# A change to a kernel

A Trainium2 kernel in Tile. Each change is traced through the code before it is run; then its result is given, and at the end why.

## The inputs

From the reference program:

~~~python
kernel_name = 'mk_recurrent_d2_jaxref_r8_7eacc9'
~~~

The reference program's inputs, by name, type and shape:

~~~text
L0_attn_x: float32 [4, 512, 128]
L0_attn_Wq: float32 [128, 128]
L0_attn_Wk: float32 [128, 128]
L0_attn_Wv: float32 [128, 128]
L0_attn_Wo: float32 [128, 128]
L0_attn_bo: float32 [128]
L0_attn_wk_comp: float32 [16]
L0_attn_wv_comp: float32 [16]
L0_attn_pe: float32 [16, 128]
L0_attn_Wg: float32 [128, 3]
L0_attn_bg: float32 [3]
L0_ffn_W1: float32 [8, 128, 512]
L0_ffn_b1: float32 [8, 512]
L0_ffn_W2: float32 [8, 512, 128]
L0_ffn_b2: float32 [8, 128]
L0_ffn_Wr: float32 [128, 8]
L0_ffn_br: float32 [8]
L1_attn_ln_w: float32 [128]
L1_attn_ln_b: float32 [128]
L1_attn_W_qkv: float32 [128, 384]
L1_attn_b_qkv: float32 [384]
L1_attn_W_proj: float32 [128, 128]
L1_attn_b_proj: float32 [128]
L1_ffn_gate_w: float32 [128, 8]
L1_ffn_gate_b: float32 [8]
L1_ffn_w1: float32 [8, 128, 512]
L1_ffn_b1: float32 [8, 512]
L1_ffn_w2: float32 [8, 512, 128]
L1_ffn_b2: float32 [8, 128]
~~~

## The kernel

This version passes the check below. Parts that the changes do not touch are left out, as marked.

~~~python
from contextlib import ExitStack
import numpy as np
import concourse.bacc as bacc
import concourse.bass as bass
import concourse.tile as tile
from concourse import mybir
from concourse.bass_types import dram_disjoint_views
from concourse.bass_utils import run_bass_kernel_spmd
F32 = mybir.dt.float32
I32 = mybir.dt.int32
F16 = mybir.dt.float16
F32R = mybir.dt.float32r
AF = mybir.ActivationFunctionType
ALU = mybir.AluOpType
AX = mybir.AxisListType
P = 128
B, S, D = 4, 512, 128
NT = S // P
H, HD = 16, 8
E, FF = 8, 512
NF = FF // P
NC = B * NT
QB = 32
NJ = S // QB
CB = 16
NB = S // CB
SB, TOPK, WIN = 8, 2, 32
NW = HD + 1
SCALE = float(1.0 / np.sqrt(HD))
EPS = 1e-5
NEG = -1e30
LOW, HIGH = 1e-30, 1e25
V_LNW, V_LNB, V_HM, V_QB, V_KB, V_WV, V_TOK, V_HK, V_HS, V_E0, V_CP, V_END = np.cumsum(
    [0, 1, 1, 4, 1, 1, 1, NT, 4, 8, 2 * NT, 1]
).tolist()
R_WK, R_BG, R_GB, R_D32, R_D8, R_A8, R_PI, R_VB, R_BO, R_BP, R_K16, R_TRI, R_I128, R_END = np.cumsum(
    [0, CB, 3 + E, E, NB, E, E, SB, D, D, D, NC, E * E, P]
).tolist()
W_1, W_2, W_B1, W_B2, W_END = np.cumsum([0, FF, FF, NF, D]).tolist()
T_SU, T_ONE, T_WM, T_QI, T_CW, T_END = np.cumsum([0, P, P, 2 * QB, S, NT * NB]).tolist()
# ... lines 41 to 52 stand in the diff
    shape[axis] = n
    return a.to_broadcast(shape)
def together(*steps):
    at = {g: 0.0 for g in steps}
    while at:
        g = min(at, key=at.get)
        try:
# ... lines 60 to 65 stand in the diff
        yield start + (end - start) * at
class Kernel:
    def __init__(self, tc, a):
        self.tc, self.nc, self.a = tc, tc.nc, a
    def tmp(self, name):
        return self.pool.tile([P, S], F32, tag="tmp", bufs=4, name=name)
    def tmp_wide(self, name):
        return self.shared("kx", 2, 4 * S, name)
    def shared(self, tag, bufs, n, name):
        return self.pool.tile([P, n], F32, tag=tag, bufs=bufs, name=name)
    def layernorm(self, src, dst, pool, tag, twice=None):
        nc = self.nc
        k = 1 if twice is None else 3
        st = pool.tile([P, NT, 6], F32, tag="ln_st", name=f"st_{tag}")
        mv = pool.tile([P, NT, 2], F32, tag="ln_mv", name=f"mv_{tag}")
        ve = pool.tile([P, k, NT], F32, tag="ln_ve", name=f"ve_{tag}")
        rs = pool.tile([P, k, NT], F32, tag="ln_rs", name=f"rs_{tag}")
        for t in range(NT):
            nc.vector.bn_stats(st[:, t, :], src[:, t, :])
        for t in range(NT):
            nc.vector.bn_aggr(mv[:, t, :], st[:, t, :])
        nc.vector.tensor_scalar_add(ve[:, 0, :], mv[:, :, 1], EPS)
        if k == 3:
            nc.vector.scalar_tensor_tensor(
                ve[:, 1:3, :], bc(ve[:, 0, :], 1, 2), EPS, bc(mv[:, :, 1], 1, 2), ALU.mult, ALU.add
            )
        def scaled(eng, to, r):
            for t in range(NT):
                eng.tensor_scalar(
                    to[:, t, :], src[:, t, :], mv[:, t, 0:1], rs[:, r, t : t + 1],
                    ALU.subtract, ALU.mult,
                )
        if k == 3:
            nc.gpsimd.tensor_tensor(rs[:, 2], ve[:, 2], self.powers[:, 0], ALU.pow)
            scaled(nc.vector, twice, 2)
            nc.gpsimd.tensor_tensor(rs[:, 0:2], ve[:, 0:2], self.powers, ALU.pow)
            scaled(nc.gpsimd, dst, 0)
        else:
            nc.gpsimd.tensor_tensor(rs[:, 0], ve[:, 0], self.powers[:, 0], ALU.pow)
            scaled(nc.vector, dst, 0)
        if k == 3:
            nc.vector.tensor_tensor(rs[:, 0, :], rs[:, 0, :], rs[:, 1, :], ALU.mult)
        return rs[:, 0, :]
    def normed(self, b):
# ... lines 110 to 114 left out
        nc.scalar.copy(xT, self.transposed(xn, f"a{b}"))
        self.xn[b] = xn
        return xT
    def store(self, layer, b, rows):
        self.nc.sync.dma_start(
            self.xs[layer][b * S : (b + 1) * S, :].rearrange("(t p) d -> p t d", p=P), rows
        )
    def transposed(self, src, tag):
        ps = self.mm(f"tr_{tag}")
        for t in range(NT):
            self.nc.tensor.transpose(ps[:, t * P : (t + 1) * P], src[:, t, 0:D], self.ident)
        return ps
    def mm(self, name):
        return self.psum.tile([P, 512], F32, tag="mm", name=name, bufs=2)
    def top2(self, sc, pool, tag):
        nc = self.nc
        d8 = bc(self.row(R_D8, E), 1, NC)
        out, cur = [], sc
        for r in range(2):
            m = pool.tile([P, NC], F32, tag=f"t2_m{r}", name=f"t2m{r}_{tag}")
            nc.vector.tensor_reduce(m, cur, AX.X, ALU.max)
            eq = pool.tile([P, NC, E], F32, tag="t2_eq", name=f"t2eq{r}_{tag}")
            nc.vector.tensor_tensor(eq, cur, bc(m, 2, E), ALU.is_equal)
            nc.vector.tensor_tensor(eq, eq, d8, ALU.mult)
            d = pool.tile([P, NC], F32, tag=f"t2_d{r}", name=f"t2d{r}_{tag}")
            nc.vector.tensor_reduce(d, eq, AX.X, ALU.max)
            oh = pool.tile([P, NC, E], F32, tag=f"t2_oh{r}", name=f"t2oh{r}_{tag}")
            nc.vector.tensor_tensor(oh, d8, bc(d, 2, E), ALU.is_equal)
            out.append((m, oh))
            if r == 0:
                nxt = pool.tile([P, NC, E], F32, tag="t2_nx", name=f"t2nx_{tag}")
                nc.vector.scalar_tensor_tensor(nxt, oh, NEG, cur, ALU.mult, ALU.add)
                cur = nxt
        return out
    def row(self, at, n):
        return self.rows[:, at : at + n]
    def vec(self, at):
        return self.vecs[:, at : at + 1]
    def dispatch(self, chosen, layer, pool):
        nc, n = self.nc, len(chosen)
        ntiles = self.ntiles[layer]
        t = lambda shape, name, dt=F32: pool.tile(shape, dt, tag=f"d_{name}", name=f"d{layer}_{name}")
        oh = chosen[0]
        if n == 2:
# ... lines 159 to 164 stand in the diff
                ps[:, k * NC * E : (k + 1) * NC * E],
                self.cst[:, at : at + P],
                flat,
                start=True,
                stop=True,
            )
        cur, nxt = self.run
        half = NC // 2
        nc.vector.tensor_copy(
            cur[:, half:, :], ps[:, NC * E : 2 * NC * E].rearrange("p (c e) -> p c e", e=E)
        )
        step = 1
        while step < NC:
            nc.vector.tensor_tensor(
                nxt[:, half:, :], cur[:, half:, :], cur[:, half - step : half + NC - step, :], ALU.add
            )
            cur, nxt = nxt, cur
            step *= 2
        slot = t([P, NC, E], "slot")
        nc.vector.tensor_tensor(
            slot,
            ps[:, 0 : NC * E].rearrange("p (c e) -> p c e", e=E),
            cur[:, half - 1 : half + NC - 1, :],
            ALU.add,
        )
        over = t([P, NC, E], "pick").rearrange("p c e -> p (c e)").rearrange("p (e c) -> p e c", e=E)
        nc.vector.tensor_tensor(
            over, bc(cur[:, half + NC - 1, :], 2, NC), bc(self.row(R_K16, NC), 1, E), ALU.is_gt
        )
        nt = t([P, E], "nt")
        nc.vector.tensor_reduce(nt, over, AX.X, ALU.add)
        tri = t([P, E, E], "tri")
        nc.vector.tensor_tensor(
            tri, bc(nt, 1, E), self.row(R_TRI, E * E).rearrange("p (a b) -> p a b", b=E), ALU.mult
        )
        first = t([P, E], "first")
        nc.vector.tensor_reduce(first, tri, AX.X, ALU.add)
        nc.vector.scalar_tensor_tensor(slot, bc(first, 1, NC), float(P), slot, ALU.mult, ALU.add)
        at = t([P, n, NC], "at")
        for k, c in enumerate(chosen):
            pick = t([P, NC, E], "pick")
            nc.vector.tensor_tensor(pick, c, slot, ALU.mult)
            nc.vector.tensor_reduce(at[:, k, :], pick, AX.X, ALU.add)
        nc.vector.tensor_tensor(nt, first, nt, ALU.add)
        past = t([P, self.ntiles[0], E], "past")[:, 0:ntiles, :]
        nc.vector.tensor_tensor(
            past, bc(self.row(R_I128, ntiles), 2, E), bc(nt, 1, ntiles), ALU.is_ge
        )
        own = t([P, ntiles], f"own{layer}")
        nc.vector.tensor_reduce(own, past, AX.X, ALU.add)
        nc.vector.tensor_scalar_min(own, own, float(E - 1))
        owni = t([P, ntiles], f"owni{layer}", I32)
        nc.vector.tensor_copy(owni, own)
        ati = t([P, 3, n, NC], f"ati{layer}", I32)
        nc.vector.tensor_copy(ati[:, 0], at)
        nc.vector.tensor_scalar(ati[:, 1], ati[:, 0], P - 1, None, ALU.bitwise_and)
        nc.vector.tensor_scalar(ati[:, 2], ati[:, 0], 7, None, ALU.arith_shift_right)
        lohi = t([P, 2, n * NC], f"lohi{layer}")
        nc.vector.tensor_copy(lohi, ati[:, 1:3].rearrange("p a k c -> p a (k c)"))
        hot = self.tmp_wide(f"hot{layer}")[:, 0 : n * NC * ntiles]
        hot = hot.rearrange("p (c i) -> p c i", i=ntiles)
        nc.vector.tensor_tensor(
            hot, bc(self.row(R_I128, ntiles), 1, n * NC), bc(lohi[:, 1], 2, ntiles), ALU.is_equal
        )
        half = self.shared("p1", 4, 2 * S, f"half{layer}").bitcast(F16)
        tiles = half[:, 0 : n * NC * ntiles].rearrange("p (c i) -> p c i", i=ntiles)
        places = []
        for c in range(0, n * NC, 8):
            if c % 16 == 0:
                two = self.shared("p1", 4, 2 * S, f"place{layer}_{c}").bitcast(F16)
                two = two.rearrange("p (c i) -> p c i", i=P)
            place = two[:, c % 16 : c % 16 + 8]
            nc.vector.tensor_tensor(
                place, bc(self.row(R_I128, P), 1, 8), bc(lohi[:, 0, c : c + 8], 2, P), ALU.is_equal
            )
            places.append(place)
            if c == 0:
# ... lines 242 to 247 stand in the diff
                inv, places[c // 8][:, c % 8], tiles[:, c], start=(c == 0), stop=(c == n * NC - 1)
            )
        got = t([P, 3, ntiles], f"got{layer}")
        nc.vector.tensor_copy(got[:, 0], inv)
        nc.vector.scalar_tensor_tensor(
            got[:, 2], got[:, 0], 0.0, self.unused[layer], ALU.is_equal, ALU.mult
        )
        if n == 2:
            nc.vector.tensor_scalar(
                got[:, 1], got[:, 0], -0.5, float(B * S), ALU.is_lt, ALU.mult
            )
            nc.vector.tensor_tensor(got[:, 2], got[:, 2], got[:, 1], ALU.add)
            nc.vector.scalar_tensor_tensor(
                got[:, 0], got[:, 0], -1.0, got[:, 0], ALU.mult, ALU.max
            )
        nc.vector.scalar_tensor_tensor(got[:, 2], got[:, 0], -1.0, got[:, 2], ALU.add, ALU.add)
        nc.vector.tensor_scalar(got[:, 1], got[:, 0], -1.0, 0.0, ALU.add, ALU.max)
        where = t([P, 2, ntiles], f"where{layer}", I32)
        nc.vector.tensor_copy(where, got[:, 1:3])
        return where[:, 0], where[:, 1], owni
    def experts(self, way, layer, pool):
        nc = self.nc
        source, to, owni = way
        w, xs = self.a[f"w{layer}"], self.xs[layer]
        ntiles = self.ntiles[layer]
        views = dram_disjoint_views(self.ys[layer], ntiles)
        got, rows = {}, {}
        def load(i):
            wt = pool.tile([P, W_END], F32, tag="wt", name=f"wt{layer}_{i}", bufs=4)
            e = nc.sync.value_load(owni[0:1, i : i + 1], min_val=0, max_val=E - 1)
            nc.sync.dma_start(wt, w[bass.ds(e, 1)].rearrange("o p n -> p (o n)"))
            got[i]["w"] = wt
        def fetch(i):
            if i % 4 == 0:
                rows[i // 4] = pool.tile(
                    [P, 4, D], F32, tag="xr", name=f"xr{layer}_{i}", bufs=2
                )
            nc.gpsimd.indirect_dma_start(
                out=rows[i // 4][:, i % 4, :],
                out_offset=None,
                in_=xs,
                in_offset=bass.IndirectOffsetOnAxis(ap=source[:, i : i + 1], axis=0),
            )
        def turn(i):
            n = min(4, ntiles - i)
            x = rows.pop(i // 4)
# ... lines 294 to 297 left out
            nc.scalar.copy(xt[:, 0 : n * P], ps[:, 0 : n * P])
# ... lines 299 to 316 left out
        def second(i):
            g = got.pop(i)
# ... lines 319 to 329 left out
            nc.gpsimd.indirect_dma_start(
                out=views[i],
                out_offset=bass.IndirectOffsetOnAxis(ap=to[:, i : i + 1], axis=0),
# ... lines 333 to 343 left out
        turn(0)
        yield 0.0
        for i in range(ntiles):
# ... lines 347 to 352 left out
            if i % 4 == 3 and i + 1 < ntiles:
                turn(i + 1)
# ... lines 355 to 359 left out
    def picked(self, k, b, layer):
        y = self.rows_of(f"yg{layer}_{b}_{k}")
        at = k * B * S + b * S
        self.nc.sync.dma_start(
            y, self.ys[layer][at : at + S, :].rearrange("(t p) d -> p t d", p=P)
        )
        return y
    def rows_of(self, name):
        return self.pool.tile([P, NT, D], F32, tag="yg", name=name, bufs=4)
# ... lines 369 to 376 left out
    def logits(self, b, xT, w, n, bias, dst, by=None):
# ... lines 378 to 383 left out
        to = dst[:, b * NT : (b + 1) * NT, :]
        ps = ps[:, : NT * n].rearrange("p (t k) -> p t k", t=NT)
        if by is not None:
            nc.vector.tensor_tensor(to, ps, bc(by, 2, n), ALU.mult)
            ps = to
        nc.vector.tensor_tensor(to, ps, bc(bias, 1, NT), ALU.add)
    def gates0(self, lg, pool):
        nc = self.nc
        g = pool.tile([P, NC, 3], F32, tag="gate", name="gate")
# ... lines 393 to 414 left out
    def setup0(self, pool):
# ... lines 416 to 429 left out
        for k in range(2):
            for to, n, mask in ((self.vw, NJ * 4, V_HK), (self.vc, 4, V_HK), (self.vs, 2, V_HS)):
# ... lines 432 to 435 left out
                to.append(t)
# ... lines 437 to 446 left out
    def ahead0(self, b, xT, pool, got):
# ... lines 448 to 468 left out
        nc.scalar.copy(v.rearrange("p t d -> p (t d)"), ps)
# ... lines 470 to 542 left out
        pick = self.tmp(f"pick_{b}").rearrange("p (r t n) -> p r t n", r=TOPK, t=SB)
        for r in range(TOPK):
# ... lines 545 to 558 left out
            nc.vector.tensor_tensor(
                pick[:, r],
# ... lines 561 to 566 left out
        nc.vector.tensor_reduce(sk.rearrange("p (r t) -> p r t", r=TOPK), pick, AX.X, ALU.add)
# ... lines 568 to 580 left out
        first = pool.tile([P, 1], F32, tag="first", name=f"first_{b}")
        nc.vector.tensor_reduce(first, n16, AX.X, ALU.min)
        nc.vector.tensor_scalar(
            none[:, :, 1], self.vecs[:, V_TOK : V_TOK + NT], first, None, ALU.is_lt
# ... lines 585 to 607 left out
    def attn0(self, b, a, gates, pool):
# ... lines 609 to 677 left out
        for half in range(2):
# ... lines 679 to 721 left out
                bc(a["none"][:, 2 * half : 2 * half + 2, :], 3, H),
                ALU.add,
            )
            nc.vector.tensor_copy(rd[:, :, 2 * H :], num[:, :, 2 * H :, HD])
            nc.vector.reciprocal(rd, rd)
            w = pool.tile([P, 2, 3 * H], F32, tag="w0", name=f"w0_{b}_{half}")
            at = b * NT + 2 * half
            nc.vector.tensor_tensor(
                w.rearrange("p i (k h) -> p i k h", k=3),
                rd.rearrange("p i (k h) -> p i k h", k=3),
                bc(gates[:, at : at + 2, :], 3, H),
                ALU.mult,
            )
            o = pool.tile([P, 2, 3 * H, HD], F32, tag="o0", name=f"o0_{b}_{half}")
            nc.vector.tensor_tensor(o, num[:, :, :, 0:HD], bc(w, 3, HD), ALU.mult)
            o = o.rearrange("p i (k h) d -> p i k (h d)", k=3)
            to = ao[:, 2 * half : 2 * half + 2, :]
            nc.vector.tensor_tensor(to, o[:, :, 0], o[:, :, 1], ALU.add)
            nc.vector.tensor_tensor(to, to, o[:, :, 2], ALU.add)
            yield 0.6 + 0.2 * half
        aT = self.tmp(f"aoT_{b}")
        nc.scalar.copy(aT, self.transposed(ao, f"ao{b}"))
        self.project(aT, self.wa[:, A_O : A_O + D], bc(self.row(R_BO, D), 1, NT), b, 0)
        yield 1.0
    def project(self, aT, w, plus, b, layer):
        nc = self.nc
        ps = self.mm(f"so{layer}_{b}")
        for t in range(NT):
            nc.tensor.matmul(
                ps[:, t * D : (t + 1) * D], aT[:, t * P : (t + 1) * P], w, start=True, stop=True
            )
        s = self.pre.tile([P, NT, D], F32, tag=f"s{b}", name=f"s{layer}_{b}")
        nc.vector.tensor_tensor(s, ps.rearrange("p (t d) -> p t d", t=NT), plus, ALU.add)
        self.s[b] = s
    def layer0(self):
        nc, pool = self.nc, self.pool
        lg = pool.tile([P, NC, 3 + E], F32, tag="lg", name="lg0")
        xT, got = {}, {}
        for b in range(B):
            xT[b] = self.normed(b)
            self.logits(
                b, xT[b], self.wa[:, A_G : A_G + 3 + E], 3 + E, self.row(R_BG, 3 + E), lg
            )
# ... lines 765 to 773 stand in the diff
        def attention():
            for b in range(B):
                nxt = self.ahead0(b + 1, xT[b + 1], pool, got) if b + 1 < B else iter(())
                done = 0.0
                for at in self.attn0(b, got[b], gates, pool):
                    yield b + at - 0.05
# ... lines 780 to 794 stand in the diff
        nc.vector.tensor_reduce(m, sc, AX.X, ALU.max)
        nc.vector.tensor_tensor(sc, sc, bc(m, 2, E), ALU.subtract)
        nc.scalar.activation(sc, sc, AF.Exp)
        s = pool.tile([P, NC], F32, tag="gs", name="gs1")
        nc.vector.tensor_reduce(s, sc, AX.X, ALU.add)
        nc.vector.reciprocal(s, s)
        nc.vector.tensor_tensor(sc, sc, bc(s, 2, E), ALU.mult)
        (_, oh1), (_, oh2) = self.top2(sc, pool, "b")
        nc.vector.tensor_tensor(oh1, oh1, oh2, ALU.add)
        nc.vector.tensor_tensor(sc, oh1, sc, ALU.mult)
        a8 = bc(self.row(R_A8, E), 1, NC)
        nc.vector.tensor_scalar(oh2, sc, 0.0, None, ALU.is_gt)
        nc.vector.tensor_tensor(oh2, oh2, a8, ALU.mult)
        nc.vector.tensor_reduce(m, oh2, AX.X, ALU.max)
        nc.vector.tensor_scalar_max(m, m, 1.0)
        nc.vector.tensor_tensor(oh1, a8, bc(m, 2, E), ALU.is_equal)
        nc.vector.tensor_tensor(sc, oh1, sc, ALU.mult)
        w = pool.tile([P, NC], F32, tag="rw1", name="rw_b")
        nc.vector.tensor_reduce(w, sc, AX.X, ALU.add)
        return oh1, w
    def setup1(self, pool):
        nc, wb = self.nc, self.wb
        ln_b = self.vec(V_LNB)
        ps = self.mm("lnb")
        for k, at in enumerate((B_Q, B_K)):
            nc.tensor.matmul(ps[:, k : k + 1], wb[:, at : at + D], ln_b, start=True, stop=True)
        nc.tensor.matmul(
            ps[:, D : 2 * D], ln_b.to_broadcast([P, P]), wb[:, B_V : B_V + D], start=True, stop=True
        )
        self.bqk = pool.tile([P, 2], F32, tag="bqk", name="bqk")
        nc.vector.tensor_tensor(self.bqk, ps[:, 0:2], self.vecs[:, V_QB : V_QB + 2], ALU.add)
        self.bv = pool.tile([P, D], F32, tag="bv", name="bv")
        nc.vector.tensor_tensor(self.bv, ps[:, D : 2 * D], self.row(R_VB, D), ALU.add)
        self.wz = wb[:, 0 : 3 * D]
        nc.vector.tensor_scalar_mul(self.wz, self.wz, self.vec(V_LNW))
    def ahead1(self, b, sc, pool, got):
        nc = self.nc
        xn = self.pre.tile([P, NT, D], F32, tag=f"xn{b}", name=f"xn1_{b}")
        zn = self.tmp(f"zn_{b}").rearrange("p (t d) -> p t d", t=NT)
        by = self.layernorm(self.x[b], xn, pool, f"z{b}", zn)
# ... lines 835 to 841 stand in the diff
        both = self.shared("v4", 1, 4 * S, f"hl_{b}").rearrange("p (n r s) -> p n r s", n=2, r=2)
        for n, (name, at) in enumerate((("q", B_Q), ("k", B_K))):
            bias = self.bqk[:, n : n + 1]
            ps = self.mm(f"{name}1_{b}")
            nc.tensor.matmul(ps, self.wz[:, at : at + D], zT, start=True, stop=True)
            hl = both[:, n]
            nc.vector.tensor_scalar_add(hl[:, 0, :].bitcast(F32R), ps, bias)
            nc.vector.scalar_tensor_tensor(
                hl[:, 1, :], ps, bias, hl[:, 0, :], ALU.add, ALU.subtract
            )
            dr = self.dram.tile([H, 4, HD, S], F32, tag=f"dr{name}", name=f"dr{name}_{b}")
            for r in range(4):
                nc.sync.dma_start(dr[:, r], hl[:, r % 2 if name == "q" else r // 2, :])
            st = self.shared(f"{name}{'wx'[n]}", 2, 4 * S, f"st{name}_{b}")
            st = st.rearrange("p (t s) -> p t s", t=4)
            nc.sync.dma_start(st, dr.rearrange("(t g) r d s -> (g r d) t s", t=4))
            strips.append(st.bitcast(F32R))
            yield 0.4 + 0.2 * len(strips)
        ps = self.mm(f"v1_{b}")
        for t in range(NT):
            nc.tensor.matmul(
                ps[:, t * D : (t + 1) * D],
                zT[:, t * P : (t + 1) * P],
                self.wz[:, B_V : B_V + D],
                start=True,
                stop=True,
            )
        va = self.va[b % 2]
        nc.vector.tensor_tensor(
            va.rearrange("p t (h k) -> p t h k", k=32)[:, :, :, 0:HD],
            ps.rearrange("p (t h d) -> p t h d", t=NT, h=H),
            bc(self.bv, 1, NT).rearrange("p t (h d) -> p t h d", h=H),
            ALU.add,
        )
        got[b] = (*strips, va)
        yield 1.0
    def attn1(self, got, ready, pool):
        nc = self.nc
        av, at, todo = {}, {}, {}
        def scores(b, t, k):
            qs, ks, _ = got[b]
            ps, p = [], []
            for hp in range(2):
# ... lines 885 to 900 left out
        def values(b, t, k, p):
            va = got[b][2]
            if k == 0:
                av[t] = self.psum.tile([P, 512], F32, tag="av", name=f"av1_{b}_{t}", bufs=1)
            for h in range(4):
                nc.tensor.matmul(
                    av[t][32 * h : 32 * h + 32, :],
                    va[:, k, (4 * t + h) * 32 : (4 * t + h) * 32 + 32],
                    p[h // 2][:, h % 2, :],
                    start=(k == 0),
                    stop=(k == NT - 1),
                )
            if k == NT - 1:
                o = self.shared("vk", 2, S, f"oT_{b}_{t}")
                nc.vector.tensor_copy(o, av.pop(t))
                todo.setdefault(at_unit + 1, []).append(lambda: turned(b, t, o))
# ... lines 917 to 932 left out
            )
            if t == 3:
                todo.setdefault(at_unit + 1, []).append(lambda: by_feature(b))
        def by_feature(b):
            aT = self.tmp(f"aT_{b}")
            nc.vector.tensor_copy(aT, self.transposed(at.pop(b), f"at{b}"))
            res = self.tmp(f"res_{b}").rearrange("p (t d) -> p t d", t=NT)
            nc.vector.tensor_tensor(
                res, self.xn[b], bc(self.row(R_BP, D), 1, NT), ALU.add
            )
            todo.setdefault(at_unit + 1, []).append(lambda: out(b, aT, res))
        def out(b, aT, res):
            self.project(aT, self.wb[:, B_P : B_P + D], res, b, 1)
            ready(b)
        units = [(b, t, k) for b in range(B) for t in range(4) for k in range(NT)]
        n = 4 * NT
        prev = None
        for at_unit, u in enumerate(units):
            p = scores(*u)
            if prev is not None:
                values(*prev)
            prev = (*u, p)
            yield (at_unit + 0.5) / n
            for f in todo.pop(at_unit, ()):
                f()
            yield (at_unit + 1) / n
        values(*prev)
        while todo:
            at_unit = min(todo)
            for f in todo.pop(at_unit):
                f()
        yield float(B)
    def certificate(self, pool):
        nc = self.nc
        x = self.cert
        n = x.shape[1]
        ok = self.shared("v4", 1, 4 * S, "ok")[:, 0:n]
        nc.vector.tensor_scalar(ok, x, LOW, None, ALU.is_ge)
        nc.vector.scalar_tensor_tensor(ok, x, HIGH, ok, ALU.is_le, ALU.mult)
        s = pool.tile([P, 1], F32, tag="ok_s", name="ok_s")
        nc.vector.tensor_reduce(s, ok, AX.X, ALU.add)
        ps = self.mm("ok")
        nc.tensor.matmul(ps[:, 0:1], self.cst[:, T_ONE : T_ONE + P], s, start=True, stop=True)
# ... lines 976 to 982 stand in the diff
        aheads = [self.ahead1(b, sc, pool, got) for b in range(B)]
        def values(k):
            va = self.shared(f"v{k}_{NJ * 4}", 1, NJ * 4 * 4 * NW, f"va{k}")
            va = va[:, 0 : NT * H * 32].rearrange("p (t n) -> p t n", t=NT)
# ... lines 987 to 1029 stand in the diff
                t = self.rows_of(f"xw_{b}")
                nc.vector.tensor_tensor(
# ... lines 1032 to 1038 stand in the diff
            nc.sync.dma_start(self.a["out"][b].rearrange("(t p) d -> p t d", p=P), o)
        def attention():
            last = 0
            for at in self.attn1(got, ready.append, pool):
                b = int(at)
                if b + 1 < B and (b or at > 0.5):
                    while last < 2 * (at - b):
                        last = next(aheads[b + 1], 2.0)
                    if at - b > 0.9:
                        last = 0
                if "silu" in way:
                    while ready:
                        gate(ready.pop(0))
                yield at / B
        def experts():
            for at in self.experts(way["to"], 1, pool):
                yield 0.9 * at
            for b in range(B):
                ys[b] = self.picked(0, b, 1)
            yield 0.94
            for b in range(B):
                self.silu(ys[b], f"b{b}")
            way["silu"] = True
            yield 1.0
        def rest():
            bad = self.certificate(pool)
            while ready:
                gate(ready.pop(0))
# ... lines 1067 to 1074 stand in the diff
            enter,
            during(*UNITS, attention1),
            during(*EXPERTS1, experts1),
        )
        return rest()
    def build(self):
        tc, nc, a = self.tc, self.nc, self.a
        with ExitStack() as ctx:
            const = ctx.enter_context(tc.tile_pool(name="const", bufs=1))
            self.psum = ctx.enter_context(
                tc.tile_pool(name="psum", bufs=1, space=bass.MemoryType.PSUM)
            )
            self.dram = ctx.enter_context(
                tc.tile_pool(name="dram", bufs=2, space=bass.MemoryType.DRAM)
            )
            def load(name, shape, eng=nc.sync, src=None, dt=F32):
                t = const.tile(shape, dt, tag=name, name=f"c_{name}")
                eng.dma_start(t, a[name] if src is None else src)
                return t
            self.x = {}
            for b in range(B):
                self.x[b] = const.tile([P, NT, D], F32, tag=f"x{b}", name=f"x_{b}")
                x_at = a["x"][b].rearrange("(t p) d -> p t d", p=P)
                nc.sync.dma_start(self.x[b], x_at)
                if b == 0:
                    self.vecs = load("vecs", [P, V_END])
                    self.ident = load("ident", [P, P], nc.scalar)
                    self.wa = load("wa", [P, A_END], nc.scalar)
                    cs = load("cs", [P, T_CS_END], nc.scalar)
                    self.rows = load(
                        "rows", [P, R_END], nc.scalar, a["rows"].partition_broadcast(P)
                    )
                    self.cos, self.sin = cs[:, T_COS : T_COS + S], cs[:, T_SIN : T_SIN + S]
            self.pe = load("pe", [CB, D + 2])
            self.h8 = load("h8", [P, 8])
            self.own16 = load("own16", [P, TOPK * SB])
            self.ntiles = [(TOPK * B * S + E * (P - 1)) // P, (B * S + E * (P - 1)) // P]
            n0, n1 = self.ntiles
            self.ids = load("ids", [P, 2 * NC + n0 + n1])
            self.unused = [self.ids[:, 2 * NC : 2 * NC + n0], self.ids[:, 2 * NC + n0 :]]
            self.cst = load("cst", [P, T_END])
            self.wb = load("wb", [P, B_END])
            self.powers = const.tile([P, 2, NT], F32, tag="powers", name="powers")
            nc.gpsimd.memset(self.powers[:, 0], -0.5)
# ... lines 1119 to 1121 left out
            self.xs, self.ys = [], []
            for layer, n in enumerate(self.ntiles):
# ... lines 1124 to 1127 left out
                ys = self.dram.tile([rows, D], F32, tag=f"ys{layer}", name=f"ys{layer}", bufs=1)
                nc.sync.dma_start(ys[rows - 1 :, :], a["x"][0, 0:1, :])
                self.ys.append(ys)
# ... lines 1131 to 1139 left out
            self.pool = ctx.enter_context(tc.tile_pool(name="work", bufs=1))
# ... lines 1141 to 1147 left out
def _tables():
# ... lines 1149 to 1152 left out
    cos, sin = np.cos(ang).astype(f).T, np.sin(ang).astype(f).T
# ... lines 1154 to 1163 left out
    tok = np.arange(S).reshape(NT, P).T
    cst[:, T_CW : T_CW + NT * NB] = (tok[:, :, None] // CB == np.arange(NB)).reshape(P, -1)
    return cs, cst
def _inputs(i):
# ... lines 1168 to 1192 left out
    tok = np.arange(S, dtype=f).reshape(NT, P).T
    cols = lambda v: v.reshape(-1, P).T
# ... lines 1195 to 1228 left out
    def experts(w1, b1, w2, b2):
        return c(
            np.concatenate(
                [
                    w1,
                    w2.reshape(E, NF, P, D).transpose(0, 2, 1, 3).reshape(E, P, FF),
                    b1.reshape(E, NF, P).transpose(0, 2, 1),
                    np.broadcast_to(b2[:, None, :], (E, P, D)),
                ],
                2,
            )
        )
    return {
# ... lines 1242 to 1262 left out
        "w0": experts(*(i[f"L0_ffn_{n}"] for n in ("W1", "b1", "W2", "b2"))),
        "w1": experts(*(i[f"L1_ffn_{n}"] for n in ("w1", "b1", "w2", "b2"))),
    }
NKEY = 2 * QB + NB + TOPK * SB
# ... lines 1267 to 1276 left out
class General:
# ... lines 1278 to 1295 left out
    def normed(self, b, layer):
# ... lines 1297 to 1299 left out
        self.nc.scalar.copy(xT, self.transposed(xn, f"{layer}{b}"))
        return xn, xT
    def transposed(self, src, tag):
        ps = self.mm(f"tr_{tag}")
        for t in range(NT):
            self.nc.tensor.transpose(ps[:, t * P : (t + 1) * P], src[:, t, :], self.ident)
        return ps
# ... lines 1307 to 1332 left out
    def spread(self, src, k, pool, tag):
# ... lines 1334 to 1340 left out
        nc.scalar.copy(sb, ps[:k, :])
# ... lines 1342 to 1344 left out
    def ffn(self, b, xT, layer, weights, bias, b2, routed, out, pool):
# ... lines 1346 to 1350 left out
        waiting = []
# ... lines 1352 to 1355 left out
        for e in range(E):
# ... lines 1357 to 1364 left out
            for f in range(NF):
# ... lines 1366 to 1373 left out
                if len(waiting) > 1:
                    second(*waiting.pop(0))
# ... lines 1376 to 1379 left out
        nc.scalar.copy(y, acc)
# ... lines 1381 to 1399 left out
    def router0(self, b, xT, pool):
# ... lines 1401 to 1418 left out
        g = pool.tile([P, NT, 3], F32, tag="gate", name=f"gate_{b}")
# ... lines 1420 to 1456 left out
    def attn0(self, b, xT, gs, out, pool):
# ... lines 1458 to 1477 left out
        nc.scalar.copy(vt[:, :, QB : 2 * QB], pv.rearrange("p (j q) -> p j q", q=QB))
# ... lines 1479 to 1551 left out
        va = pool.tile([NKEY, NJ, D], F32, tag="va", name=f"va_{b}")
        for jq in range(NJ // 4):
# ... lines 1554 to 1558 left out
            nc.scalar.copy(
                va[:, jq * 4 : jq * 4 + 4, :],
# ... lines 1561 to 1613 left out
        def values(jq, gp, p):
            n = f"{b}_{jq}_{gp}"
            if gp == 0:
                av[jq] = self.psum.tile([P, 512], F32, tag="av", name=f"av_{n}", bufs=1)
            for gg in range(2):
                g = 2 * gp + gg
                ps = self.mm(f"ptr_{n}_{gg}")
                for c in range(4):
                    nc.tensor.transpose(
                        ps[:NKEY, c * P : (c + 1) * P], p[:, gg * 4 + c, :], self.ident
                    )
                pT = pool.tile([NKEY, 512], F32, tag="pT", name=f"pT_{n}_{gg}", bufs=3)
                nc.scalar.copy(pT, ps[:NKEY, :])
                for c in range(4):
                    nc.tensor.matmul(
                        av[jq][32 * g : 32 * g + 32, c * P : (c + 1) * P],
                        va[:, jq * 4 + c, 32 * g : 32 * g + 32],
                        pT[:, c * P : (c + 1) * P],
                        start=True,
                        stop=True,
                    )
            if gp == 1:
                ex = pool.tile([P, 4, 4, QB], F32, tag="ex", name=f"ex_{n}")
                nc.vector.tensor_tensor(
                    ex,
                    av.pop(jq).rearrange("p (c h q) -> p c h q", c=4, h=4),
                    bc(bc(self.vecs[:, GV_HM : GV_HM + 4], 1, 4), 3, QB),
                    ALU.mult,
                )
                nc.vector.tensor_reduce(
                    aoT[:, jq * P : (jq + 1) * P].rearrange("p (c q) -> p c q", c=4),
                    ex.rearrange("p c h q -> p c q h"),
                    AX.X,
                    ALU.add,
                )
        units = [(jq, gp) for jq in range(NJ // 4) for gp in range(2)]
        prev = None
        for i, u in enumerate(units):
            p = scores(*u)
            if prev is not None:
                values(*prev)
            prev = (*u, p)
            yield 0.14 + 0.84 * (i + 1) / len(units)
        values(*prev)
# ... lines 1658 to 1704 left out
        (_, oh1), (_, oh2) = self.top2(sc, pool, f"b{b}")
# ... lines 1706 to 1714 left out
    def attn1(self, b, xn, xT, out, pool):
        nc = self.nc
        zn = pool.tile([P, NT, D], F32, tag="zn", name=f"zn_{b}")
        self.layernorm(xn, zn, pool, f"z{b}")
        zT = pool.tile([P, S], F32, tag="zT", name=f"zT_{b}")
        nc.vector.tensor_scalar(
            zT, self.transposed(zn, f"z{b}"), self.vec(GV_LNW), self.vec(GV_LNB), ALU.mult, ALU.add
# ... lines 1722 to 1724 left out
        for t in range(4):
            for dst, at, bias in ((qa, GB_Q, GV_QB), (ka, GB_K, GV_KB)):
                ps = self.mm(f"qk{at}_{b}_{t}")
                nc.tensor.matmul(
                    ps, self.wb[:, at + t * P : at + (t + 1) * P], zT, start=True, stop=True
                )
                nc.scalar.activation(dst[:, t, :], ps, AF.Identity, bias=self.vec(bias + t))
        va = pool.tile([P, NT, H * 32], F32, tag="va1", name=f"va1_{b}")
        for t in range(NT):
            ps = self.mm(f"v1_{b}_{t}")
            nc.tensor.matmul(
                ps,
                zT[:, t * P : (t + 1) * P],
# ... lines 1738 to 1741 left out
            nc.vector.tensor_tensor(va[:, t, :], ps, self.row(GR_VB, H * 32), ALU.add)
# ... lines 1743 to 1772 left out
        at = pool.tile([P, NT, D], F32, tag="at", name=f"at_{b}")
# ... lines 1774 to 1785 left out
        def values(t, k, hp, p):
            if (k, hp) == (0, 0):
                av[t] = self.psum.tile([P, 512], F32, tag="av", name=f"av1_{b}_{t}", bufs=1)
            for i in range(2):
                h = 2 * hp + i
                nc.tensor.matmul(
                    av[t][32 * h : 32 * h + 32, :],
                    va[:, k, (4 * t + h) * 32 : (4 * t + h) * 32 + 32],
                    p[:, i, :],
                    start=(k == 0),
                    stop=(k == NT - 1),
                )
            if (k, hp) == (NT - 1, 1):
                o = pool.tile([P, S], F32, tag="oT", name=f"oT_{b}_{t}", bufs=2)
                nc.scalar.copy(o, av.pop(t))
                ps = self.mm(f"otr_{b}_{t}")
                for q in range(NT):
                    nc.tensor.transpose(
                        ps[:, q * P : (q + 1) * P], o[:, q * P : (q + 1) * P], self.ident
                    )
                v = ps.rearrange("p (q h k) -> p q h k", q=NT, h=4)
                rd = pool.tile([P, NT, 4], F32, tag="rd", name=f"rd_{b}_{t}", bufs=2)
                nc.vector.reciprocal(rd, v[:, :, :, HD])
                nc.vector.tensor_tensor(
                    at[:, :, t * 32 : (t + 1) * 32].rearrange("p q (h d) -> p q h d", h=4),
                    v[:, :, :, 0:HD],
                    bc(rd, 3, HD),
                    ALU.mult,
                )
        units = [(t, k, hp) for t in range(4) for k in range(NT) for hp in range(2)]
        prev = None
        for i, u in enumerate(units):
            p = scores(*u)
            if prev is not None:
                values(*prev)
            prev = (*u, p)
            yield 0.45 + 0.5 * (i + 1) / len(units)
        values(*prev)
        aT = pool.tile([P, S], F32, tag="aT", name=f"aT_{b}")
        nc.scalar.copy(aT, self.transposed(at, f"at{b}"))
# ... lines 1826 to 1903 left out
def _general_tables():
# ... lines 1905 to 1908 left out
    cos, sin = np.cos(ang).astype(f).T, np.sin(ang).astype(f).T
# ... lines 1910 to 1929 left out
def _general_inputs(i):
# ... lines 1931 to 1958 left out
    cols = lambda v: v.reshape(-1, P).T
    vecs = np.concatenate(
        [
# ... lines 1962 to 1966 left out
            i["L0_attn_pe"].T,
# ... lines 1968 to 1988 left out
    first = lambda w: c(w.transpose(1, 0, 2))
    second = lambda w: c(w.reshape(E, NF, P, D).transpose(2, 0, 1, 3))
    return {
# ... lines 1992 to 1998 left out
        "w1a": first(i["L0_ffn_W1"]),
        "w2a": second(i["L0_ffn_W2"]),
        "b2a": c(i["L0_ffn_b2"]),
        "w1b": first(i["L1_ffn_w1"]),
# ... lines 2003 to 2019 left out
~~~

## The check

Each version is built for the chip and then run in the instruction-level simulator with its race detector on. The run must end, and the outputs must be finite and agree with the reference within bounds. A version can fail by a data race, a semaphore race, a deadlock, NaN or inf, wrong values, a read of memory that it has not written, or a refusal by the build. The simulator fills memory that was never written with NaN and refuses most reads of bytes that still belong to an earlier tile. Tile gives a tile its slot at its first write; tiles of one tag take their slots in the order in which the code first writes them, while other ready work may be reordered; a deadlock over slots is found when the kernel is built.

## Change 1, to the kernel above

~~~diff
--- before.py
+++ after.py
@@ -41,12 +41,20 @@
 T_COS, T_SIN, T_CS_END = 0, S, 2 * S
 A_Q, A_QS, A_K, A_KS, A_V, A_O, A_G, A_END = np.cumsum([0, D, D, D, D, D, D, 3 + E]).tolist()
 B_Q, B_K, B_V, B_P, B_G, B_END = np.cumsum([0, D, D, D, D, E]).tolist()
-T = 190
-BATCHES = (42, 90, 140, T - 2, T + 28)
-EXPERTS0 = 52, T
-STEPS = tuple(T + t for t in (4, 15, 19, 20, 21, 23, 25, 26, 29, 32, 33, 34, 38, 42, 46, 50))
-UNITS = T + 36, T + 250
-EXPERTS1 = T + 80, T + 246
+T = 205
+BATCHES = (42, 100, T, T + 33, T + 65)
+EXPERTS0 = 54, T
+STEPS = {
+    "pick": (3, 8, 22, 42),
+    "gate": (9, 21, 40, 68),
+    "norm": (14, 28, 44, 73),
+    "turn": (20, 36, 50, 79),
+    "strips": (36, 39, 42),
+    "values": (35, 67),
+    "route": (82, 90, 100),
+}
+UNITS = T + 66, T + 279
+EXPERTS1 = T + 112, T + 275
 def bc(ap, axis, n):
     a = ap.unsqueeze(axis)
     shape = list(a.shape)
@@ -60,6 +68,12 @@
             at[g] = next(g)
         except StopIteration:
             del at[g]
+def result(steps):
+    while True:
+        try:
+            next(steps)
+        except StopIteration as e:
+            return e.value
 def during(start, end, steps):
     yield start
     for at in steps:
@@ -159,6 +173,7 @@
             oh = t([P, NC, E], "oh")
             nc.vector.tensor_tensor(oh, chosen[0], chosen[1], ALU.add)
         flat = oh.rearrange("p c e -> p (c e)")
+        yield
         ps = self.mm(f"rank{layer}")
         for k, at in ((0, T_SU), (1, T_ONE)):
             nc.tensor.matmul(
@@ -242,6 +257,7 @@
                 nc.vector.tensor_tensor(
                     tiles, hot, bc(self.ids[:, 0 : n * NC], 2, ntiles), ALU.mult
                 )
+        yield
         inv = self.mm(f"inv{layer}")[:, 0:ntiles]
         for c in range(n * NC):
             nc.tensor.matmul(
@@ -765,9 +781,13 @@
         self.setup0(pool)
         chosen, (w1, w2) = self.router0(lg, pool)
         first = self.ahead0(0, xT[0], pool, got)
-        for _ in range(2):
-            next(first)
-        way = self.dispatch(chosen, 0, pool)
+        sort = self.dispatch(chosen, 0, pool)
+        next(sort)
+        next(first)
+        next(first)
+        next(sort)
+        next(first)
+        way = result(sort)
         gates = self.gates0(lg, pool)
         together(first)
         self.setup1(pool)
@@ -780,15 +800,18 @@
                     while done < at:
                         done = next(nxt, 2.0)
                     yield b + at
+        ys = {}
+        def pick(b):
+            ys[b] = [self.picked(k, b, 0) for k in range(2)]
         def gate(b):
-            y = [self.picked(k, b, 0) for k in range(2)]
+            y = ys.pop(b)
             of = lambda w: bc(w[:, b * NT : (b + 1) * NT], 2, D)
             nc.gpsimd.tensor_tensor(y[1], y[1], of(w2), ALU.mult)
             nc.vector.tensor_tensor(y[0], y[0], of(w1), ALU.mult)
             nc.vector.tensor_tensor(y[0], y[0], y[1], ALU.add)
             self.silu(y[0], f"a{b}")
             self.gated(y[0], self.s[b], self.x[b], self.x[b])
-        return attention(), self.experts(way, 0, pool), gate
+        return attention(), self.experts(way, 0, pool), (pick, gate)
     def router1(self, sc, pool):
         nc = self.nc
         m = pool.tile([P, NC], F32, tag="gm", name="gm1")
@@ -835,7 +858,7 @@
         self.xn[b] = xn
         yield 0.2
         zT = self.pre.tile([P, S], F32, tag=f"xT{b}", name=f"zT_{b}")
-        nc.scalar.copy(zT, self.transposed(zn, f"z{b}"))
+        nc.vector.tensor_copy(zT, self.transposed(zn, f"z{b}"))
         self.logits(b, zT, self.wb[:, B_G : B_G + E], E, self.row(R_GB, E), sc, by)
         yield 0.4
         strips = []
@@ -976,7 +999,7 @@
         bad = pool.tile([P, 1], I32, tag="bad", name="bad")
         nc.vector.tensor_scalar(bad, ps[:, 0:1], float(P * n), None, ALU.is_lt)
         return bad
-    def layer1(self, gate0):
+    def layer1(self, pick0, gate0):
         nc, pool = self.nc, self.pool
         sc = pool.tile([P, NC, 3 + E], F32, tag="lg", name="sc1")[:, :, 0:E]
         got, way, ys, ready = {}, {}, {}, []
@@ -987,43 +1010,6 @@
             nc.gpsimd.memset(va, 0.0)
             nc.gpsimd.memset(va.rearrange("p t (h k) -> p t h k", k=32)[:, :, :, HD], 1.0)
             self.va.append(va)
-        def enter():
-            self.va = []
-            step = iter(STEPS)
-            yield next(step)
-            gate0(0)
-            values(0)
-            yield next(step)
-            next(aheads[0])
-            yield next(step)
-            next(aheads[0])
-            yield next(step)
-            gate0(1)
-            yield next(step)
-            next(aheads[0])
-            yield next(step)
-            next(aheads[0])
-            yield next(step)
-            next(aheads[1])
-            yield next(step)
-            next(aheads[0])
-            yield next(step)
-            gate0(2)
-            yield next(step)
-            next(aheads[1])
-            yield next(step)
-            next(aheads[2])
-            yield next(step)
-            gate0(3)
-            values(1)
-            yield next(step)
-            next(aheads[2])
-            yield next(step)
-            next(aheads[3])
-            yield next(step)
-            next(aheads[3])
-            yield next(step)
-            route()
         def route():
             chosen, w = self.router1(sc, pool)
             for b in range(B):
@@ -1032,7 +1018,22 @@
                     t, self.xn[b], bc(w[:, b * NT : (b + 1) * NT], 2, D), ALU.mult
                 )
                 self.store(1, b, t)
-            way["to"] = self.dispatch([chosen], 1, pool)
+            way["to"] = yield from self.dispatch([chosen], 1, pool)
+        def enter():
+            self.va = []
+            routing = route()
+            do = {
+                "pick": pick0,
+                "gate": gate0,
+                "norm": lambda b: next(aheads[b]),
+                "turn": lambda b: next(aheads[b]),
+                "strips": lambda k: next(aheads[0]),
+                "values": values,
+                "route": lambda k: next(routing, None),
+            }
+            for at, k, what in sorted((at, k, w) for w in STEPS for k, at in enumerate(STEPS[w])):
+                yield T + at
+                do[what](k)
         def gate(b):
             o = self.tmp(f"o_{b}").rearrange("p (t d) -> p t d", t=NT)
             self.gated(ys[b], self.s[b], self.x[b], o)
@@ -1067,8 +1068,8 @@
             return bad
         return enter(), attention(), experts(), rest
     def both(self):
-        attention0, experts0, gate0 = self.layer0()
-        enter, attention1, experts1, rest = self.layer1(gate0)
+        attention0, experts0, gates0 = self.layer0()
+        enter, attention1, experts1, rest = self.layer1(*gates0)
         together(
             (float(np.interp(at, range(B + 1), BATCHES)) for at in attention0),
             during(*EXPERTS0, experts0),
~~~

### Trace

**Step 1. The hunks in order.**
- Constants: `T`, `BATCHES`, `EXPERTS0`, `UNITS` and `EXPERTS1` move, and `STEPS` becomes a dict of times by kind.
- `result(steps)`: drains a generator and returns its value.
- `dispatch`: two bare `yield`s, before the `rank` PSUM tile and before the `inv` PSUM tile. Among the tags live across them are `d_*`, `p1` (`half`, `place`) and `mm`.
- `layer0`: `dispatch` is interleaved with three steps of `ahead0(0)`.
- `pick` is split from `gate`; this touches `yg` (4 slots).
- `ahead1`: the PSUM to SBUF copy of `zT` moves from ScalarE to VectorE.
- `layer1`: new signature, a rebuilt `enter`, and `route` becomes a generator.
- `both`: unpacks the pair.

**Step 2. Python flow of the new generators.** In `layer0`, `sort` gets two `next` calls, which reach its two yields, and `result(sort)` runs the rest and catches `StopIteration`, returning `where[:, 0], where[:, 1], owni`. `experts` unpacks three values, so the shape agrees. In `layer1`, `way["to"] = yield from self.dispatch(...)` needs three resumptions. `"route": (82, 90, 100)` gives three, and the last ends the generator, which `next(routing, None)` absorbs. `way["to"]` is set at T+100, and `experts1` starts at T+112. `layer0` returns `(pick, gate)`, and `self.layer1(*gates0)` matches `pick0, gate0`. The third `next(first)` has no default, so `ahead0` must yield at least three times; its lines are left out.

**Step 3. The order produced by `sorted`.** Offsets from T: pick0 3, pick1 8, gate0 9, norm0 14, turn0 20, gate1 21, pick2 22, norm1 28, values0 35, strips0 36, turn1 36, strips1 39, gate2 40, strips2 42, pick3 42, norm2 44, turn2 50, values1 67, gate3 68, norm3 73, turn3 79, route 82, 90, 100. Tuples compare by time, then `k`, then name, so 36 puts strips (k=0) before turn (k=1).

`ahead1` yields 0.2, 0.4, 0.6, 0.8, 1.0. For batch 0, norm takes 0.2, turn 0.4 and the three strips the rest. The last writes `self.va[0]`, appended at 35, before 42. Batch 0 is complete at 42, and units start at 66.

**Step 4. Does each gate find its data?** `gate(b)` reads `self.s[b]` from layer 0's `project`. `BATCHES` completes batches 0 to 3 at 100, T, T+33 and T+65. The gates come at T+9, T+21, T+40 and T+68, each later. `picked` reads `ys[0]`; experts end at T and the first pick is at T+3, so the DRAM reads follow the scatter writes in code order and Tile tracks that dependency. `ys.pop(b)` follows `pick(b)` in all four cases.

**Step 5. Can the `yg` slots lock?** Four slots. pick0 and pick1 fill all four; gate0 at 9 frees two and gate1 at 21 frees two; pick2 takes two at 22; gate2 at 40 frees them; pick3 takes two at 42 and gate3 ends them at 68. The route at 82 takes four `xw_` tiles, each freed by its store. Never more than four live.

**Step 6. The value tiles.** `values(k)` reuses tag `v{k}_64`, one slot, which by `setup0`'s `range(2)` also seems to hold layer 0's window values of that parity. An early memset would wait for later readers. Even batch 2 ends at T+33, against values0 at T+35. Odd batch 3 ends at T+65, against values1 at T+67. Layer 1 needs `self.va[1]` in `aheads[1]`, which `attention` resumes when `at > 0.5`: unit 8, near T+66+213/8 = T+92.6. It was appended at T+67.

**Step 7. The single `ln_rs` slot.** `by = rs[:, 0, :]` lives from norm to turn. If norm(b+1) preceded turn(b) in the code, its write would wait for a later read. The order is norm0, turn0, norm1, turn1, norm2, turn2, norm3, turn3. Strictly alternating, so no overlap.

**Step 8. Layer 1 dispatch held open from 90 to 100.** n=1, NC=16: c = 0 and 8 share one `two`, so `half` plus one `place` hold two of four `p1` slots. About three attention units fall between (213/64 = 3.3 each). The unit's probability tiles are indexed `p[h // 2][:, h % 2, :]`; if they use `p1`, each unit takes two. Is there a cycle? With two slots left, unit u fills both, and unit u+1's exponent write waits until `values(u)` has read them. `values(u)` is emitted after `scores(u+1)`, but it depends on unit u's tiles and `av`, not on u+1's output. Its matmuls are on TensorE, not on the engine of the waiting exponent write, so it runs and frees both. The `inv` matmuls wait on `place`, `tiles` and an `mm` slot, whose earlier users depend on those progressing units. It makes progress, only slower.

**Step 9. The `kx` slots there.** Batch 0's k strip holds one and `hot1` takes the other at 90. `hot` is last read by the `tiles` product in the same step. Batch 1's k strip comes at about 92.6, after that reader in code order. `ntiles[1]` = 3064//128 = 23, so `hot` is 368 columns, well inside.

**Step 10. Layer 0 dispatch held open.** n=2: c = 0, 8, 16, 24 gives two `place` tiles plus `half`, three of four `p1` slots, during `ahead0`'s third step. The deciding lines of `ahead0` are left out; the printed part shows `tmp`, not `p1`. `rank` and `inv` are each taken after their yield, so no `mm` slot is held open.

**Step 11. `tmp`, four slots.** `zn_0` now lives from 14 to 20 and `zn_1` from 28 to 36, beside `ahead0(3)`, which runs between T and T+33; formerly T+15 to T+19 fell in the last batch alone. A lock needs `ahead0` or its neighbours to need all four at once. The lines that settle it are not printed. `sc`, `xn` and `zT` are complete at 79, before the route reads `sc` and `xn` at 82.

**Step 12. `nc.vector.tensor_copy(zT, ...)`.** Source is one PSUM tensor in fp32, destination SBUF fp32, 128 by 512 on both sides. The PSUM page of the Trainium skill lets VectorE read PSUM in any dtype, and its bank collisions between engines are serialised by Tile. `dst` xn is written on GpSimd from SBUF only, unchanged.

**Step 13. Weighing.** No arithmetic changes, and every printed producer precedes its consumer in the new order. The remaining hazard is a slot deadlock through the unseen `ahead0` lines, over `tmp` or `p1`. The riskiest new access is the `inv` matmul reading `place` and `tiles` after interleaved attention work; it is closed by those tiles staying held until the read, while `values(*prev)` frees the other slots. The forecast is a pass, with deadlock as the main alternative.

Verdict before the run: it passes the check (chance of passing: 80 in 100).

### Result

The version passed the check. It also gave the right result on a Trainium2 chip.

## Why change 1 passed

A near version deadlocked:

~~~text
DeadlockException: Deadlock detected!
Tile va0_2792 (needed by I-2793, InstMemset from kernel.py::1010) is waiting for a slot of tag 'v0_64' of pool 'work' (bufs=1); all of that tag's slots are held by v0_64_254.
Tile yg0_2_0_3059 (needed by I-3060, InstDMACopy from kernel.py::379) is waiting for a slot of tag 'yg' of pool 'work' (bufs=4); all of that tag's slots are held by yg0_0_0_2750, yg0_0_1_2752, yg0_1_0_2805, yg0_1_1_2807.
If the tiles on a line above must be live at the same time, raise bufs= for their tag or give some of them another tag.
  line 2017, in kernel: with tile.TileContext(nc) as tc:
~~~

From that version to this one:

~~~diff
--- before.py
+++ after.py
@@ -50,6 +50,6 @@
     "norm": (14, 28, 44, 73),
     "turn": (20, 36, 50, 79),
-    "strips": (24, 28, 32),
-    "values": (4, 66),
+    "strips": (36, 39, 42),
+    "values": (35, 67),
     "route": (82, 90, 100),
 }
~~~

The fragile place is the one slot of tag `v0_64`. `values(0)` takes it for layer 1's value tile, but layer 0's even batches, by the parity that step 6 infers from left-out lines, still use the old tile there. `BATCHES` ends batch 2, the last even one, at T+33, and `"values": (35, 67)` emits the memset at T+35. The odd tile has the same margin of two: batch 3 ends at T+65, `values(1)` comes at T+67.

The near version had `"values": (4, 66)`. Its message shows the T+4 memset of `va0` waiting on `v0_64_254`; by `BATCHES`, batch 2 was still being emitted until T+33. The four `yg` holders are the tiles of pick 0 and pick 1. Likely `gate(0)`'s GpSimd multiply sat behind the blocked memset, so no `yg` slot was freed and the load for batch 2 stuck as well. The message names the waits, not that middle link.

Moving `strips` to 36, 39, 42 goes with it: the third strips step reads `self.va[b % 2]`, which is appended only at 35. With the old 32 the list would still be empty.

The deciding rule is slot order, from the check's text and the message: on a single-slot tag, a tile's first write waits until every earlier holder's uses are done, and those uses must not depend on what stands behind it.

The trace in hindsight. The forecast was right. Step 6 decided it, comparing batch 2's end at T+33 with `values(0)` at T+35 and batch 3's end at T+65 with 67. Step 3 closed the companion point, `self.va[0]` appended at 35 and read at 42. One detail of step 1 is false: it lists `mm` among the tags live across the two yields, but `rank` is taken after the first yield and last read before the second, and `inv` is taken after the second, as step 10 says. Step 13 ranked the `inv` matmul as the riskiest access, though the near version broke at the value tile.

Step 6 inferred `setup0`'s use of the tag; the message's `v0_64_254` supports it. Steps 8, 10 and 11 rested on left-out lines of `scores` and `ahead0`. The pass settles that `p1` and `tmp` do not deadlock when built, and that `ahead0` yields at least three times.

To carry over. When a schedule of emission times is changed and a single-slot tag passes from one phase to the next, compare the new tile's first write with the emission end of the last batch that uses the old tile, for each parity, and check that list entries are appended before the step that indexes them.
